# A change to a kernel

A Trainium2 kernel in raw Bass. Each change is traced through the code before it is run; then its result is given, and at the end why.

## The inputs

From the reference program:

~~~python
kernel_name = 'mk_seq_postln_d1_jaxref_r8_557d6e'
~~~

The reference program's inputs, by name, type and shape:

~~~text
L0_attn_x: float32 [8, 512, 128]
L0_attn_Wq: float32 [128, 128]
L0_attn_Wk: float32 [128, 64]
L0_attn_Wv: float32 [128, 64]
L0_attn_Wo: float32 [128, 128]
L0_attn_lambda_q1: float32 [4]
L0_attn_lambda_k1: float32 [4]
L0_attn_lambda_q2: float32 [4]
L0_attn_lambda_k2: float32 [4]
L0_attn_rms_w: float32 [8]
L0_ffn_router_w: float32 [128, 8]
L0_ffn_router_b: float32 [8]
L0_ffn_w1: float32 [8, 128, 1024]
L0_ffn_w2: float32 [8, 512, 128]
~~~

## The kernel

This version passes the check below. Parts that the changes do not touch are left out, as marked.

~~~python
import math
from contextlib import ExitStack
import numpy as np
import concourse.bass as bass
from concourse import mybir
F32 = mybir.dt.float32
BF16 = mybir.dt.bfloat16
U32 = mybir.dt.uint32
I32 = mybir.dt.int32
ALU = mybir.AluOpType
ACT = mybir.ActivationFunctionType
AX = mybir.AxisListType
B, T, E = 8, 512, 128
P = 128
H, KVH = 16, 8
HD = E // H // 2
NI = T // P
NX = 8
FFN = 512
NF = FFN // P
LAMBDA_INIT = 0.8 - 0.6 * math.exp(-0.3 * 12)
RMS_EPS, LN_EPS = 1e-6, 1e-5
MASKED = -1e30
BIG = 3e38
MINUS_ONES = float(np.uint32(0xBF80BF80).view(np.float32))
Q_PART = [0, 0, 0, 1, 1, 2]
K_PART = [0, 1, 2, 0, 1, 0]
TERMS = len(Q_PART)
L = 64
NB = T // L
KROWS = TERMS * HD
MAXROWS = 3
VW = 2 * HD + 1
SUPER = KVH // 2
NS = B * SUPER
CH = [0, 8, 1, 7, 2, 6, 3, 5, 4]
NC = len(CH)
NU = 2 * NC
LAG = 2
PHASES = NS + LAG
STEPS = [(0, 1), (2, 3), (3, 2), (4, 5), (5, 4), (6, 7), (7, 6), (8, 8)]
PIECES = [(0, 0, 256), (0, 256, T), (2, 448, T), (1, 64, 288), (1, 288, T), (4, 384, T), (3, 128, T), (5, 192, T),
          (6, 320, T), (7, 256, T)]
PV_AT = {3: [0], 5: [1, 2], 6: [3], 7: [4, 5], 8: [6]}
PV_TAIL_AT = {0: [7], 1: [8, 9]}
NPV = len(PIECES)
WARM_WAIT = 46
WARM = [[3, 3, 0, 3, 3, 3, 3, 3, 5], [3, 3, 0, 3, 3, 3, 3, 3, 3], [3, 3, 1]]
NEWTON = 15
FLOOR = 2 * HD * RMS_EPS
SLOT = 256
NSLOT = B * T // SLOT + NX - 1
NTILE = B * T // P
PAD = T + SLOT
REGION = B * T + PAD
GROUP_BATCH = [B - 3, B - 2, B - 1]
FULL = [-((NX * (SLOT - 1) - T * (b + 1)) // SLOT) for b in GROUP_BATCH[:2]]
COUNT = [FULL[0], FULL[1] - FULL[0], NSLOT - FULL[1]]
FIRST = [0, FULL[0], FULL[1]]
BLOCKS = B * T // P + NX - 1 - 2 * FULL[1]
SHORT = 2 * COUNT[2] - BLOCKS
PAIRS = COUNT[2] - SHORT
ORDER = list(range(COUNT[2]))
COLUMN = list(range(FIRST[2])) + [FIRST[2] + i for i in ORDER]
WIDE = [2] * FIRST[2] + [2 if i < PAIRS else 1 for i in ORDER]
def before(j, steps):
    return sum(steps(i) for i in range(j))
def ln_before(j):
    return before(j, lambda i: 2 + 3 * WIDE[i])
def norm_before(j):
    return before(j, lambda i: WIDE[i])
def roots_before(j):
    return before(j, lambda i: 1 + WIDE[i])
def outs_before(j, par):
    return before(j, lambda i: 16 * WIDE[i] if i % 2 == par else 0)
SORTED_ROWS = NX * REGION + PAD
RING = 4
WRING = 10
LAST = NSLOT - 2
XW = E + 2
PAIR_USES = [(2, "turn_max", 1), (4, "turn_ot", 3)]
BATCH_USES = [(2, "q", -4), (2, "k", -3), (2, "v", -2)]
FOR_DVE = ("wo", "router", "rank")
CHAIN = {"turn_attn": (8, 6), "wo": (9, 6), "norm": (10, 1), "turn_x1": (10, 6), "router": (11, 2),
         "chances": (11, 6), "rank": (12, 1), "sort": (12, 3)}
CHAIN_SHORT = {"turn_attn": (8, 2), "wo": (8, 4), "norm": (8, 5), "turn_x1": (9, 1), "router": (9, 3),
               "chances": (9, 4), "rank": (9, 6), "sort": (9, 7)}
CHAIN_USES = ["turn_attn", "wo", "turn_x1", "router", "rank"]
TAIL = [("turn_ot", NS - 1)] + [(name, B - 1) for name in CHAIN_USES]
TAIL_NO = {use: n for n, use in enumerate(TAIL)}
CHAIN_GROUP = {**CHAIN, "rank": (12, 2), "sort": (12, 6)}
JOBS = {"guess": (7, 8, 3), "stats": (9, 14, 6), "choose": (11, 6, 8), "chance": (12, 0, 2),
        "place": (12, 4, 3)}
JOBS_SHORT = {"stats": (8, 9), "choose": (9, 7), "chance": (9, 12), "place": (9, 13)}
def jobs_at(g, u):
    for b in range(B - 1):
        for name, (lag, first, steps) in JOBS.items():
            if b == B - 3 and name == "place":
                first = 8
            if b == B - 2 and name in JOBS_SHORT:
                lag, first = JOBS_SHORT[name]
                if (SUPER * b + lag, first) == (g, u):
                    for k in range(steps):
                        yield name, b, k
            else:
                k = (g - SUPER * b - lag) * NU + u - first
                if 0 <= k < steps:
                    yield name, b, k
def chain_at(name, g, t):
    for b in range(B - 1):
        lag, slot = {B - 3: CHAIN_GROUP, B - 2: CHAIN_SHORT}.get(b, CHAIN)[name]
        if (SUPER * b + lag, slot) == (g, t):
            return b
    return None
def uses(g, t):
    found = []
    for slot, name, lag in PAIR_USES:
        if slot == t and 0 <= g - lag < NS and (name, g - lag) not in TAIL_NO:
            found.append((name, g - lag))
    for slot, name, lag in BATCH_USES:
# ... lines 121 to 128 left out
def rings():
    nat, st, nat_out, st_out = {}, {}, 0, 0
    nat_at, st_at = [], []
    for g in range(PHASES):
        for t in range(NC):
            if g < NS:
                for u in (2 * t, 2 * t + 1):
                    nat["max", g, u] = len(nat_at)
                    nat_out += 1
                    nat_at.append(nat_out)
            if 0 <= g - LAG < NS:
                for u in (2 * t, 2 * t + 1):
                    st["exp", g - LAG, u] = len(st_at)
# ... lines 142 to 153 left out
NAT_NO, ST_NO, NAT_OUT, ST_OUT = rings()
NAT_RING, ST_RING = 3, 4
def build(nc, xT, x, wq, wv, wo, lam, rms, router_w, router_b, w12, c_rope, c_sign, c_ident, c_mask, c_tri, c_iota,
          c_rows, c_pad, out):
    with ExitStack() as ctx:
        def sb(name, shape, dt=F32):
            return ctx.enter_context(nc.sbuf_tensor(name, shape, dt))
        def bank(name, width=512):
            return ctx.enter_context(nc.psum_tensor(name, [P, width], F32))
        def sem(name):
            return ctx.enter_context(nc.semaphore(name))
        qk_parts = nc.dram_tensor("qk_parts", (B, 2, TERMS, HD // 2, 2, SUPER * 2, 4, T), BF16).ap()
        max_rows = nc.dram_tensor("max_rows", (NS, 2, 3, 2, 2, NB, L), BF16).ap()
        x_sorted = nc.dram_tensor("x_sorted", (SORTED_ROWS, XW), F32).ap()
# ... lines 168 to 183 left out
        lam_d = sb("lam_d", [P, 4])
# ... lines 185 to 191 left out
        xr = sb("xr", [P, 4, T])
        rot = sb("rot", [P, 2, T])
# ... lines 194 to 230 left out
        BT = [P, NI, NX]
        logit = sb("logit", BT)
        less = sb("less", BT)
        chance = sb("chance", BT)
        coded = sb("coded", BT)
        chosen = sb("chosen", [P, 2, NI, NX], BF16)
# ... lines 237 to 244 left out
        NG = max(COUNT)
# ... lines 246 to 265 left out
        NL = COUNT[2]
# ... lines 267 to 282 left out
        XS = RING * SLOT // P * XW
        wbuf = sb("wbuf", [P, RING, 3 * FFN])
        xr_flat = xr[:, :, :].rearrange("p i t -> p (i t)")
        xs = xr_flat[:, 0:XS].rearrange("p (n a d) -> p n a d", n=RING, a=SLOT // P)
        xst = xr_flat[:, XS:XS + 2 * SLOT].rearrange("p (n t) -> p n t", n=2)
# ... lines 288 to 307 left out
        s_const = sem("s_const")
        s_kminus = sem("s_kminus")
        s_xt = sem("s_xt")
        s_xn = sem("s_xn")
        s_half = sem("s_half")
        s_mzero = sem("s_mzero")
        s_vzero = sem("s_vzero")
        s_lam = sem("s_lam")
        s_lexp = sem("s_lexp")
        s_won = sem("s_won")
        s_first = sem("s_first")
        s_xr = sem("s_xr")
        s_swap = sem("s_swap")
        s_rot = sem("s_rot")
        s_split = [sem("s_split_q"), sem("s_split_k")]
        s_written = [sem("s_written_q"), sem("s_written_k")]
        s_vaug = sem("s_vaug")
        s_qd = [sem(f"s_qd{i}") for i in range(SUPER)]
        s_kd = [sem(f"s_kd{i}") for i in range(SUPER)]
        s_nat = sem("s_nat")
        s_nfree = sem("s_nfree")
        s_mt = sem("s_mt")
        s_msp = sem("s_msp")
        s_mw = sem("s_mw")
        s_mrow = [sem(f"s_mrow{i}") for i in range(SUPER)]
# ... lines 333 to 374 left out
        RT_STEPS = 12
        def wait(eng, s, n):
            if not isinstance(n, int) or n > 0:
                eng.wait_ge(s, n)
        def nat_wait(eng, no):
            if no >= NAT_RING:
                eng.wait_ge(s_nfree, NAT_OUT[no - NAT_RING])
        def st_wait(eng, no):
            if no >= ST_RING:
                eng.wait_ge(s_sfree, ST_OUT[no - ST_RING])
        def place(name, n):
            if (name, n) in TAIL_NO:
                return pv_b, s_tail, TAIL_NO[name, n], s_tfree
            if name in FOR_DVE:
                return nat_b[NAT_NO[name, n] % NAT_RING], s_nat, NAT_NO[name, n], s_nfree
            return st_b[ST_NO[name, n] % ST_RING], s_st, ST_NO[name, n], s_sfree
        def emptied(eng, name, n):
            if (name, n) in TAIL_NO:
                eng.wait_ge(s_tfree, TAIL_NO[name, n] + 1)
            elif name in FOR_DVE:
                eng.wait_ge(s_nfree, NAT_OUT[NAT_NO[name, n]])
            else:
                eng.wait_ge(s_sfree, ST_OUT[ST_NO[name, n]])
        def batch_of(g, lag):
            b = (g - lag) // SUPER
            return b if (g - lag) % SUPER == 0 and 0 <= b < B else None
        def over(a, shape, axis):
            return a.unsqueeze(axis).to_broadcast(shape)
# ... lines 403 to 414 left out
        ALL_CONST = 16 * len(consts)
        TERMS_OF = [sorted(enumerate(parts_of), key=lambda of: of[1]) for parts_of in (Q_PART, K_PART)]
        PART_DONE = [1, 3, 4]
        ROPE_ORDER, ROPE_BANK = [0, 2, 1, 3], [2, 3, 5, 6, 7, 4]
        def rotated(bn, a):
            return 6 * (bn - 1) + 3 * a
        def write_part(eng, bn, a, only, done=None):
            wait(eng, s_split[a], 4 * bn + PART_DONE[only])
            for term, part in TERMS_OF[a]:
                if part == only:
                    eng.dma_start(qk_parts[bn, a, term].rearrange("d f x w t -> (d f x w) t"),
                                  parts[:, a, part, :]).then_inc(done or s_written[a], 16)
        def write_parts(eng, bn, a):
            for part in range(len(PART_DONE)):
                write_part(eng, bn, a, part)
        def group_of(s, r):
            return L * (s % SUPER // 2) + L // 2 * r
        def load_rows(eng, dst, s, a, done):
            for r in range(2):
                lo = group_of(s, r)
                eng.dma_start(dst[lo:lo + KROWS, s % 2].rearrange("p v j t -> p (v j t)"),
                              qk_parts[s // SUPER, a, :, :, :, 2 * (s % SUPER) + r].rearrange("m d f w t -> (m d f) (w t)"))\
                    .then_inc(done, 16)
        STORED = 16 * TERMS
        EARLY = 16 * K_PART.count(0)
        def written(a, batches):
            return STORED * batches - (EARLY if a and batches else 0)
        LOADED = 16 * 2
        MAXED = 16 * 2
        @block.sync
        def _(sp):
            def max_out(s):
                wait(sp, s_sfree, ST_OUT[ST_NO["turn_max", s]])
                for j in range(2):
                    sp.dma_start(max_rows[s, :, :, :, j].rearrange("r k v q l -> (r k v) q l"),
                                 mturn[:, L * j:L * j + L]).then_inc(s_mw, 16)
            def max_in(s):
                wait(sp, s_mw, 32 * (s + 1))
                for r in range(2):
                    lo = group_of(s, r) + KROWS
                    sp.dma_start(qd[lo:lo + MAXROWS, s % 2].rearrange("p v j t -> p (v j t)"),
                                 max_rows[s, r].rearrange("k v j q l -> k (v j q l)")).then_inc(s_mrow[s % SUPER], 16)
            sp.dma_start(xt_s[:, :], xT[:, 0]).then_inc(s_xt, 16)
            def swap(bn, a):
                wait(sp, s_sfree, ST_OUT[ST_NO["qk"[a], bn]])
                for half in range(2):
                    lo, other = P // 2 * half, P // 2 * (1 - half)
                    sp.dma_start(xr[lo:lo + P // 2, 2 * a + 1, :], rot[other:other + P // 2, a, :]).then_inc(s_swap, 16)
            def operands(s):
                b, q = s // SUPER, s % SUPER
                if s >= SUPER:
                    wait(sp, s_st, ST_NO["exp", s - SUPER, NU - 1] + 1)
                for a, dst, done in ((1, kd, s_kd), (0, qd, s_qd)):
                    if s or a:
                        wait(sp, s_written[a], written(a, b + 1))
                        load_rows(sp, dst, s, a, done[q])
            sp.dma_start(bits[:, :, :], c_mask).then_inc(s_bits, 16)
            write_parts(sp, 0, 0)
            write_part(sp, 0, 1, 2)
            sp.wait_ge(s_kminus, 1)
            sp.wait_ge(s_early, EARLY)
            operands(0)
            sp.wait_ge(s_first, 3)
            sp.dma_start(xt_s[:, :], xT[:, 1]).then_inc(s_xt, 16)
            for g in range(PHASES):
                if g == 2:
                    sp.dma_start(x_sorted[NX * REGION:SORTED_ROWS, :], c_pad).then_inc(s_spare, 16)
                if g + 1 < NS:
                    operands(g + 1)
                if 0 <= g - 1 < NS:
                    max_out(g - 1)
                for a in range(2):
                    if batch_of(g, a - 4):
                        swap(batch_of(g, a - 4), a)
                if 0 <= g - 1 < NS:
                    max_in(g - 1)
                for a in range(2):
                    if batch_of(g, a - 3):
                        write_parts(sp, batch_of(g, a - 3), a)
                b = batch_of(g, -2)
                if b and b + 1 < B:
                    wait(sp, s_sfree, ST_OUT[ST_NO["v", b]])
                    sp.dma_start(xt_s[:, :], xT[:, b + 1]).then_inc(s_xt, 16)
                for b in range(B - 1):
                    if g == SUPER * b + (CHAIN_SHORT if b == B - 2 else CHAIN)["wo"][0] + 1:
                        emptied(sp, "wo", b)
                        sp.dma_start(xn[:, :, :], x[(b + 1) * T:(b + 2) * T, :].rearrange("(i p) d -> p i d", p=P))\
                            .then_inc(s_xn, 16)
            def weights(j):
                if j in FIRST:
                    sp.wait_ge(s_es, FIRST.index(j) + 1)
                if j == RING:
                    sp.wait_ge(s_pv, NPV * NS)
                wait(sp, s_y, j - WRING + 1)
                c = COLUMN[j]
                row = sp.value_load(es_i[0:1, c:c + 1], min_val=0, max_val=(NX - 1) * P)
                sp.dma_start(w_slots[j % WRING], w12[bass.ds(row, P), :]).then_inc(s_wg[j % WRING], 16)
            AHEAD = {RING: list(range(RING, FIRST[2])), FIRST[2]: [FIRST[2]]}
# ... lines 513 to 545 left out
        def _(pe):
            def nat_bank(s, u):
                return nat_b[NAT_NO["max", s, u] % NAT_RING]
            def st_bank(s, u):
                return st_b[ST_NO["exp", s, u] % ST_RING]
            def mask(bk, lo, h, wide, table, first, step, cols, start):
                for c in range(2):
                    pe.matmul(bk[L * c:L * c + L, :].rearrange("p (n t) -> p n t", t=L)[:, first:first + step * (wide - 1) + 1:step, cols],
                              unit_h[lo:lo + L // 2, h, :], table[lo:lo + L // 2, h, 0:wide, cols],
                              start=start, stop=True, skip_group_check=not start)
            def nat_mask(s, u):
                i = CH[u // 2]
                bk, lo = nat_bank(s, u), group_of(s, u % 2)
                first, step, wide = (NB - 1 - i, i, 2) if 0 < i < NB else (NB - 1, 1, 1)
                mask(bk, lo, 0, wide, mask_h, first, step, slice(0, L), True)
                mask(bk, lo, 1, wide, mask_h, first, step, slice(L // 2, L), False)
            def nat_part(s, u, second):
                i = CH[u // 2]
                bk, lo, wa = nat_bank(s, u), group_of(s, u % 2), L * (NB - i)
                n, cols, keys = (i - 1, slice(wa, T), T - wa) if second else (NB - 1 - i, slice(0, wa), wa)
                for c in range(2):
                    m = pe.matmul(bk[L * c:L * c + L, cols], qd[lo:lo + KROWS, s % 2, second, c, L * n:L * n + L],
                                  kd[lo:lo + KROWS, s % 2, second, c, 0:keys],
                                  start=False, stop=True, skip_group_check=True)
                return m
            def st_mask(s, u):
                i = CH[u // 2]
                bk, lo = st_bank(s, u), group_of(s, 1 - u % 2)
                step, wide = (NB - i, 2) if 0 < i < NB else (NB, 1)
                mask(bk, lo, 1, wide, turned_h, 0, step, slice(0, L), True)
                mask(bk, lo, 0, wide, turned_h, 0, step, slice(0, L // 2), False)
            def st_part(s, u, second):
                i = CH[u // 2]
                bk, lo, wa = st_bank(s, u), group_of(s, 1 - u % 2), L * (NB - i)
                n, cols, queries = (NB - i, slice(wa, T), slice(wa, T)) if second else (i, slice(0, wa), slice(L * i, T))
                for c in range(2):
                    m = pe.matmul(bk[L * c:L * c + L, cols],
                                  kd[lo:lo + KROWS + MAXROWS, s % 2, second, c, L * n:L * n + L],
                                  qd[lo:lo + KROWS + MAXROWS, s % 2, second, c, queries],
                                  start=False, stop=True, skip_group_check=True)
                return m
# ... lines 587 to 630 left out
            def project_first(a, bk):
                wait(pe, s_xr, 2)
                for c in range(4):
                    lo, f = 32 * c, c % 2
                    pe.matmul(bk[lo:lo + 32, :], wq_s[:, 2 * a, lo:lo + 32], xr[:, 2 * f, :], start=True, stop=False)
                wait(pe, s_xr, 4)
                wait(pe, s_sign, 16 + a + 1)
                for c in range(4):
                    lo, f = 32 * c, c % 2
                    m = pe.matmul(bk[lo:lo + 32, :], wq_s[:, 2 * a + 1, lo:lo + 32], xr[:, 2 * f + 1, :], start=False,
                                  stop=True)
                return m
            def project_v(bk):
                for i in range(NI):
                    m = pe.matmul(bk[:, L * i:L * i + L], xt_s[:, i * P:(i + 1) * P], wv_s[:, :], start=True, stop=True)
                return m
# ... lines 647 to 703 left out
            def warm(n):
                for _ in range(n):
                    pe.matmul(pv_b[:, :], ident_b, bits[:, 2:6, :].rearrange("p h t -> p (h t)"), start=True, stop=True)
# ... lines 707 to 735 left out
            def turn_x(j):
                k, n = j // RING, j % RING
                if j == 0:
                    wait(pe, s_sfree, ST_OUT[-1])
                wait(pe, s_xs[n], 16 * (k + 1))
                wait(pe, s_xst, j)
                for a in range(WIDE[j]):
                    m = pe.transpose(banks[4][:, a * P:(a + 1) * P], xs[:, n, a, 0:E], ident[:, :])
                m.then_inc(s_xturn, 1)
# ... lines 745 to 759 left out
            def down(j):
                n = j % RING
                wait(pe, s_u, NF * (j + 1))
                if j >= 2:
                    wait(pe, s_ln, ln_before(j - 2) + 1 + WIDE[j - 2])
                for a in range(WIDE[j]):
                    for f in range(NF):
                        m = pe.matmul(banks[5 + n % 2][:, a * P:(a + 1) * P],
                                      u_s[:, n % 2, f, a * P:(a + 1) * P],
                                      w_slots[j % WRING][:, 2 * FFN + f * P:2 * FFN + (f + 1) * P],
                                      start=f == 0, stop=f == NF - 1)
                m.then_inc(s_y, 1)
# ... lines 772 to 805 left out
        def _(act):
# ... lines 807 to 810 left out
            def exp(s, u):
                pos, r = u // 2, 1 - u % 2
                no = ST_NO["exp", s, u]
                wait(act, s_st, no + 1)
                if s:
                    piece = max(n for n in range(NPV) if pos in STEPS[PIECES[n][0]])
                    wait(act, s_pv, NPV * (s - 1) + piece + 1)
                nc.scalar.activation(prob[:, pos, r, :], st_b[no % ST_RING][:, :], ACT.Exp,
                                     scale=HD ** -0.5).then_inc(s_sfree, 1)
            def take_v(src, bn, done):
                for j in range(2):
                    for h in range(2):
                        nc.scalar.activation(v_aug[L * j:L * j + L, bn % 2, :, h:NB:2, VW * j:VW * j + 2 * HD],
                                             src[L * h:L * h + L, 0:NI * L]
                                             .rearrange("p (i k v) -> p k i v", k=KVH, v=2 * HD),
                                             ACT.Copy).then_inc(done, 1)
            def take(name, n):
                if name in FOR_DVE:
                    return
                bk, done, no, free = place(name, n)
                wait(act, done, no + 1)
                if name == "v":
                    wait(act, s_pv, NPV * SUPER * (n - 1))
                    take_v(bk, n, s_sfree)
                    return
                if name == "turn_max":
                    wait(act, s_mw, 32 * n)
                    dst, src = mturn[:, :], bk[0:96, 0:P // 2].bitcast(BF16)
                elif name == "turn_ot":
                    q = n % SUPER
                    if q == 0 and n:
                        wait(act, s_post, 4 * (n // SUPER - 1) + 1)
                    dst = on_s[:, :, 2 * q:2 * q + 2, :, :].rearrange("p i k r c -> p i (k r) c")
                    src = bk[:, :].rearrange("p (i t c) -> p i t c", i=NI, t=4)[:, :, :, 0:2 * VW]
                elif name == "turn_attn":
                    if n:
                        emptied(act, "wo", n - 1)
                    dst, src = dt_s[:, :], bk[:, :]
                elif name in "qk":
                    a = "qk".index(name)
                    wait(act, s_split[a], 4 * n)
                    dst, src = rot[:, a, :], bk[:, :]
                else:
                    if n:
                        emptied(act, "router", n - 1)
                    dst, src = x1t[:, :], bk[:, :]
                nc.scalar.activation(dst, src, ACT.Copy).then_inc(free, 1)
            def chances(b):
                wait(act, s_rt, RT_STEPS * b + 2)
                wait(act, s_rt, RT_STEPS * (b - 1) + 9)
                nc.scalar.activation(chance[:, :, :].rearrange("p i e -> p (i e)"),
                                     less[:, :, :].rearrange("p i e -> p (i e)"), ACT.Exp).then_inc(s_rexp, 1)
            def take_ot(s):
                wait(act, s_pv, NPV * (s + 1))
                nc.scalar.activation(ot[:, :], pv_b[:, :], ACT.Copy).then_inc(s_ot, 1)
            def part(a, k):
                if k == 0:
                    wait(act, s_first, a + 1)
                wait(act, s_split[a], 2 * k)
                nc.scalar.activation(parts[:, a, k, :], (banks[a][:, :], rest[:, a, :])[k], ACT.Copy)\
                    .then_inc(s_split[a], 1)
            for i in range(2):
                wait(act, s_spread, 4 + i + 1)
                nc.scalar.activation(rope[:, i, :], banks[ROPE_BANK[4 + i]][:, :], ACT.Copy).then_inc(s_rows, 1)
            for a in range(2):
                for k in range(2):
                    part(a, k)
            write_part(act, 0, 1, 1)
            act.wait_ge(s_first, 3)
            act.wait_ge(s_vzero, 3)
            take_v(banks[4], 0, s_vaug)
            wait(act, s_written[0], STORED)
            load_rows(act, qd, 0, 0, s_qd[0])
            act.wait_ge(s_qd[0], LOADED)
            for dst, src in consts:
                nc.scalar.dma_start(dst, src).then_inc(s_const, 16)
            nc.scalar.dma_start(xn[:, :, :], x[0:T, :].rearrange("(i p) d -> p i d", p=P)).then_inc(s_xn, 16)
            act.wait_ge(s_lam, 2)
            nc.scalar.activation(lam_d[:, 2:4], lam_d[:, 0:2], ACT.Exp).then_inc(s_lexp, 1)
            for g in range(PHASES):
                for t in range(NC):
                    if t == 2 and 0 <= g - LAG - 1 < NS:
                        take_ot(g - LAG - 1)
                    if 0 <= g - LAG < NS:
                        exp(g - LAG, 2 * t)
                        exp(g - LAG, 2 * t + 1)
                    for name, n in uses(g, t):
                        take(name, n)
                    b = chain_at("chances", g, t)
                    if b is not None:
                        chances(b)
            def normalise(j):
                n = j % RING
                wait(act, s_rs2, roots_before(j + 1))
                wait(act, s_outs[n % 2], outs_before(j, j % 2))
                for a in range(WIDE[j]):
                    nc.scalar.activation(ynorm[:, n % 2, a, :], ymix[:, n % 2, a, :], ACT.Identity,
                                         bias=shift2[:, n % 2, a:a + 1],
                                         scale=rstd2[:, n % 2, a:a + 1]).then_inc(s_norm, 1)
            def take_x(j):
                wait(act, s_xturn, j + 1)
                wait(act, s_h, NF * (j - 1))
                nc.scalar.copy(xst[:, j % 2, 0:P * WIDE[j]], banks[4][:, 0:P * WIDE[j]]).then_inc(s_xst, 1)
            def silu(j):
                for f in range(NF):
                    if (j, f) == (3, 2):
                        normalise(0)
                    if (j, f) == (3, NF - 1):
                        chances(B - 1)
                    wait(act, s_h, NF * j + f + 1)
                    wait(act, s_u, NF * (j - 1) + f + 1)
                    nc.scalar.activation(sa[:, f, 0:P * WIDE[j]], banks[f][:, 0:P * WIDE[j]], ACT.Silu).then_inc(s_silu, 1)
            take_ot(NS - 1)
            take("turn_ot", NS - 1)
            silu(0)
            take_x(1)
# ... lines 927 to 947 left out
        def _(pool):
            pool.memset(half[:, :], -0.5).then_inc(s_half, 1)
            pool.memset(kd[:, :, :, :, :].rearrange("p n v j t -> p (n v j t)").bitcast(F32), MINUS_ONES)\
                .then_inc(s_kminus, 1)
            pool.memset(v_aug[:, :, :, :, :].rearrange("p b k n v -> p (b k n v)"), 0.0).then_inc(s_vzero, 1)
            for j in range(2):
                pool.wait_ge(s_vzero, j + 1)
                pool.memset(v_aug[L * j:L * j + L, :, :, :, VW * j + 2 * HD:VW * j + VW]
                            .rearrange("p b k n v -> p (b k n) v"), 1.0).then_inc(s_vzero, 1)
            def rotate(bn, a):
                n = rotated(bn, a)
                wait(pool, s_sfree, ST_OUT[ST_NO["qk"[a], bn]])
                nc.gpsimd.tensor_tensor(xr[:, 2 * a, :], rot[:, a, :], rope[:, 0, :], ALU.mult).then_inc(s_rot, 1)
                wait(pool, s_swap, 32 * (2 * (bn - 1) + a + 1))
                nc.gpsimd.tensor_tensor(xr[:, 2 * a + 1, :], xr[:, 2 * a + 1, :], rope[:, 1, :], ALU.mult).then_inc(s_rot, 1)
                wait(pool, s_rot, n + 2)
                nc.gpsimd.tensor_tensor(rot[:, a, :], xr[:, 2 * a, :], xr[:, 2 * a + 1, :], ALU.add).then_inc(s_rot, 1)
            def split(bn, a, k):
                wait(pool, s_split[a], 4 * bn + k)
                if k == 0:
                    wait(pool, s_rot, rotated(bn, a) + 3)
                if k != 1:
                    wait(pool, s_written[a], written(a, bn))
                if a and k == 0 and bn == 1:
                    pool.wait_ge(s_early, EARLY)
                if k == 0:
                    m = nc.gpsimd.tensor_copy(parts[:, a, 0, :], rot[:, a, :])
                elif k == 1:
                    m = nc.gpsimd.tensor_tensor(rest[:, a, :], rot[:, a, :], parts[:, a, 0, :], ALU.subtract)
                elif k == 2:
                    m = nc.gpsimd.tensor_copy(parts[:, a, 1, :], rest[:, a, :])
# ... lines 979 to 981 left out
            def split_max(s):
# ... lines 983 to 985 left out
                if s:
                    wait(pool, s_sfree, ST_OUT[ST_NO["turn_max", s - 1]])
                nc.gpsimd.tensor_copy(msplit[:, :, 0, :], src).then_inc(s_msp, 1)
                wait(pool, s_msp, n + 1)
# ... lines 990 to 995 left out
            NH = NI * KVH * 2
            values = on_s[:, :, :, :, :].rearrange("p i k r (j v) -> p (i k r) j v", v=VW)
            heads = at[:, :, :].rearrange("p (n j) v -> p n j v", j=2)
            def over_total(b):
                emptied(pool, "turn_ot", SUPER * b + SUPER - 1)
                if b == 0:
                    pool.wait_ge(s_lam, 3)
                wait(pool, s_post, 4 * b)
                nc.gpsimd.tensor_scalar(low[:, :], values[:, :, 0, 2 * HD], lam_n[:, 0:1], None, ALU.mult)\
# ... lines 1005 to 1013 left out
            def difference(b):
                wait(pool, s_post, 4 * b + 1)
                wait(pool, s_low, 2 * b + 2)
                nc.gpsimd.tensor_tensor(dif[:, :, :], heads[:, :, 0, :], heads[:, :, 1, :], ALU.add).then_inc(s_post, 1)
                wait(pool, s_floor, 3 * b + 1)
                nc.gpsimd.tensor_tensor(floor[:, :], both[:, :], both[:, :], ALU.mult).then_inc(s_floor, 1)
                wait(pool, s_floor, 3 * b + 2)
                nc.gpsimd.tensor_scalar(floor[:, :], floor[:, :], FLOOR, None, ALU.mult).then_inc(s_floor, 1)
# ... lines 1022 to 1034 left out
            def inverse_root(b):
                n = NEWTON * b
                for k in range(3):
                    m = n + 3 + 4 * k
                    wait(pool, s_newton, m)
                    nc.gpsimd.tensor_tensor(ny[:, :], rinv[:, :], rinv[:, :], ALU.mult).then_inc(s_newton, 1)
                    wait(pool, s_newton, m + 1)
                    nc.gpsimd.tensor_tensor(ny[:, :], ny[:, :], nv[:, :], ALU.mult).then_inc(s_newton, 1)
                    wait(pool, s_newton, m + 2)
                    nc.gpsimd.tensor_scalar(ny[:, :], ny[:, :], 1.5, None, ALU.add).then_inc(s_newton, 1)
                    wait(pool, s_newton, m + 3)
                    nc.gpsimd.tensor_tensor(rinv[:, :], rinv[:, :], ny[:, :], ALU.mult).then_inc(s_newton, 1)
            def rms_norm(b):
                wait(pool, s_newton, NEWTON * (b + 1))
                wait(pool, s_post, 4 * b + 3)
                if b:
                    wait(pool, s_sfree, ST_OUT[ST_NO["turn_attn", b - 1]])
                nc.gpsimd.tensor_tensor(dn[:, :, :], dif[:, :, :],
                                        rinv[:, :].unsqueeze(2).to_broadcast([P, NH, 2 * HD]), ALU.mult)\
                    .then_inc(s_post, 1)
# ... lines 1055 to 1067 left out
            def sort(b):
                wait(pool, s_x1, NI * (b + 1))
                pool.wait_ge(s_zero, 3)
                wait(pool, s_rt, RT_STEPS * b + 10)
                wait(pool, s_pos, b + 1)
                if b == B - 1:
                    wait(pool, s_padded, 16 * NX)
                for n in range(NI * b, NI * b + NI):
                    nc.gpsimd.indirect_dma_start(out=x_sorted,
                                                 out_offset=bass.IndirectOffsetOnAxis(pos_u[:, n:n + 1], 0),
                                                 in_=x1_all[:, n, :], in_offset=None)\
                        .then_inc(s_scat[max(0, b - GROUP_BATCH[0])], 16)
# ... lines 1080 to 1115 left out
            def scatter(j):
                if j < LAST:
                    pool.wait_ge(s_norm, norm_before(j + 1))
                else:
                    pool.wait_ge(s_last, j - LAST + 1)
                for a in range(WIDE[j]):
                    nc.gpsimd.indirect_dma_start(out=out, out_offset=bass.IndirectOffsetOnAxis(row_u[:, j, a:a + 1], 0),
                                                 in_=ynorm[:, j % 2, a, :], in_offset=None)\
                        .then_inc(s_outs[j % 2], 16)
            def spread(j):
                par, w = j % 2, WIDE[j]
                pool.wait_ge(s_ln, ln_before(j + 1))
                wait(pool, s_norm, norm_before(j - 1))
                nc.gpsimd.tensor_tensor(rstd2[:, par, 0:w], var2[:, par, 0:w], half[:, 0:w], ALU.pow).then_inc(s_rs2, 1)
                if j >= LAST:
                    return
                pool.wait_ge(s_rs2, roots_before(j) + 1)
                for a in range(w):
                    nc.gpsimd.tensor_scalar(shift2[:, par, a:a + 1], bag2[:, par, a, 0:1], rstd2[:, par, a:a + 1],
                                            -1.0, ALU.mult, ALU.mult).then_inc(s_rs2, 1)
# ... lines 1136 to 1154 left out
        def _(dve):
            V = nc.vector
# ... lines 1157 to 1160 left out
            def first_rest(a, k):
                wait(dve, s_split[a], 2 * k + 1)
                src, dst = ((banks[a][:, :], rest[:, a, :]), (rest[:, a, :], parts[:, a, 2, :]))[k]
                V.tensor_tensor(dst, src, parts[:, a, k, :], ALU.subtract).then_inc(s_split[a], 1)
            dve.wait_ge(s_xt, 16)
            for a in range(2):
                for n in (2 * a, 2 * a + 1):
                    dve.wait_ge(s_spread, n + 1)
                    V.tensor_tensor(xr[:, ROPE_ORDER[n], :], xt_s[:, :], banks[ROPE_BANK[n]][:, :], ALU.mult)\
                        .then_inc(s_xr, 1)
                if a == 0:
                    dve.wait_ge(s_sign, 16)
                    dve.wait_ge(s_wq, 16)
                V.tensor_tensor(wq_s[:, 2 * a + 1, :], wq_s[:, 2 * a + 1, :], sign[:, :], ALU.mult)\
                    .then_inc(s_sign, 1)
            V.memset(mr[:, :, :, :, :].rearrange("p a r i n -> p (a r i n)"), -BIG).then_inc(s_mzero, 1)
            for a in range(2):
                for k in range(2):
                    first_rest(a, k)
            NH = NI * KVH * 2
            def head_constants():
                dve.wait_ge(s_const, ALL_CONST)
                V.tensor_tensor(lam_p[:, :, :], lam_s[:, 0:4:2, :], lam_s[:, 1:4:2, :], ALU.mult).then_inc(s_lam, 1)
                dve.wait_ge(s_lam, 1)
                V.tensor_reduce(lam_d[:, 0:2], lam_p[:, :, :], AX.X, ALU.add).then_inc(s_lam, 1)
                dve.wait_ge(s_lexp, 1)
                V.tensor_scalar(lam_n[:, :], lam_d[:, 3:4], lam_d[:, 2:3], -LAMBDA_INIT, ALU.subtract, ALU.add)\
                    .then_inc(s_lam, 1)
                V.tensor_scalar(rms_c[:, :], rms_s[:, :], (1.0 - LAMBDA_INIT) * math.sqrt(2 * HD), None, ALU.mult)\
                    .then_inc(s_lam, 1)
                dve.wait_ge(s_lam, 4)
                V.tensor_scalar(wo_n[:, :], wo_s[:, :], rms_c[:, 0:1], None, ALU.mult).then_inc(s_won, 1)
                V.tensor_copy(x1_all[:, :, E + 1].bitcast(U32), io_token).then_inc(s_zero, 1)
            def first_guess(b, k):
                n = NEWTON * b
                if k == 0:
                    wait(dve, s_ss, b + 1)
                    wait(dve, s_newton, n)
# ... lines 1199 to 1206 left out
            def row_max(s, u):
                no, i = NAT_NO["max", s, u], CH[u // 2]
                if u < 2:
                    wait(dve, s_mt, 2 * (s - 1))
                wait(dve, s_nat, no + 1)
                V.tensor_reduce(mr[:, s % 2, u % 2, i, i:i + NB],
                                nat_b[no % NAT_RING][:, :].rearrange("p (n t) -> p n t", t=L), AX.X, ALU.max)\
                    .then_inc(s_nfree, 1)
            def pair_max(s):
                wait(dve, s_nfree, NAT_OUT[NAT_NO["max", s, NU - 1]])
                wait(dve, s_msp, 4 * (s - 2) + 2)
                V.tensor_reduce(mt[:, s % 2, :, 0, ::-1], mr[:, s % 2, :, 0:NB, 0:NB], AX.X, ALU.max).then_inc(s_mt, 1)
                V.tensor_reduce(mt[:, s % 2, :, 1, :], mr[:, s % 2, :, 1:NC, NB:2 * NB], AX.X, ALU.max).then_inc(s_mt, 1)
            def take(name, n):
# ... lines 1221 to 1233 left out
                else:
                    if n in GROUP_BATCH:
                        V.tensor_copy(total[:, n - GROUP_BATCH[0], :], bk[:, NI * NX:NI * NX + NX]).then_inc(s_total, 1)
                    V.tensor_tensor(coded[:, :, :], bk[:, 0:NI * NX].rearrange("p (i e) -> p i e", i=NI),
                                    over(io_region, BT, 1), ALU.add).then_inc(free, 1)
            def stats(b, k):
                if k < NI:
                    emptied(dve, "wo", b)
                    V.bn_stats(bst[:, k, :], res[:, k, :]).then_inc(s_bn, 1)
                else:
                    wait(dve, s_bn, 8 * b + 4)
                    if k == NI:
                        dve.nop(nofuse=True)
                    for i in (2 * (k - NI), 2 * (k - NI) + 1):
                        V.bn_aggr(bag[:, i, :], bst[:, i, :]).then_inc(s_bn, 1)
            def choose(b, k):
                n, new = RT_STEPS * b, chosen[:, b % 2, :, :]
                wait(dve, s_rt, n + k)
# ... lines 1252 to 1272 left out
            def chance_of(b, k):
                wait(dve, s_rt, RT_STEPS * b + 8 + k)
                if k == 0:
                    wait(dve, s_rexp, b + 1)
                    V.tensor_reduce(rsum[:, :], chance[:, :, :], AX.X, ALU.add).then_inc(s_rt, 1)
                else:
                    V.reciprocal(x1_all[:, NI * b:NI * b + NI, E], rsum[:, :]).then_inc(s_rt, 1)
            def place_of(b, k):
                wait(dve, s_rt, RT_STEPS * b + 10 + k)
                if k == 0:
                    emptied(dve, "rank", b)
                    V.tensor_tensor(place_f[:, :, :], coded[:, :, :], chosen[:, b % 2, :, :], ALU.mult)\
                        .then_inc(s_rt, 1)
                elif k == 1:
                    V.tensor_reduce(pos_f[:, :], place_f[:, :, :], AX.X, ALU.add).then_inc(s_rt, 1)
                else:
                    V.tensor_copy(pos_u[:, NI * b:NI * b + NI], pos_f[:, :]).then_inc(s_pos, 1)
                    if b in GROUP_BATCH[:2]:
                        group(GROUP_BATCH.index(b))
            def job(name, b, k):
                if name == "guess":
                    first_guess(b, k)
                elif name == "stats":
                    stats(b, k)
                elif name == "choose":
                    choose(b, k)
                elif name == "chance":
                    chance_of(b, k)
                else:
                    place_of(b, k)
            group_steps = [0]
            def step(ins):
                group_steps[0] += 1
                ins.then_inc(s_group, 1)
                dve.wait_ge(s_group, group_steps[0])
            def rows_of_batch(b):
                wait(dve, s_x1, NI * b)
                wait(dve, s_rstd, 2 * b + 2)
                for i in range(NI):
                    V.tensor_scalar(x1_all[:, NI * b + i, 0:E], res[:, i, :], bag[:, i, 0:1], rstd[:, i:i + 1],
                                    ALU.subtract, ALU.mult).then_inc(s_x1, 1)
# ... lines 1314 to 1380 left out
            def valid_rows():
                n = COUNT[2]
                per, lanes = [P, n, NX], [P, n, SLOT // P]
                step(V.tensor_tensor(last[:, 0:NX], io_region, total[:, 2, :], ALU.add))
                step(V.tensor_tensor(dlast[:, :], last[:, 1:NX + 1], last[:, 0:NX], ALU.subtract))
                step(V.tensor_tensor(pm[:, 0:n, :], past[:, 0:n, :], over(dlast[:, :], per, 1), ALU.mult))
                step(V.tensor_reduce(sums[:, 0:n], pm[:, 0:n, :], AX.X, ALU.add))
                step(V.scalar_tensor_tensor(sums2[:, 0:n], sums[:, 0:n], last[:, 0:1], base_f[:, 0:n],
                                            ALU.add, ALU.subtract))
                V.tensor_tensor(valid[:, :, :], over(io_lane, lanes, 1), over(sums2[:, 0:n], lanes, 2), ALU.is_lt)\
                    .then_inc(s_valid, 1)
            dve.wait_ge(s_mzero, 3)
            for g in range(PHASES):
                for u in range(NU):
                    if g < NS:
                        row_max(g, u)
                    if u % 2:
                        for name, n in uses(g, u // 2):
                            take(name, n)
                    for name, b, k in jobs_at(g, u):
                        job(name, b, k)
                if g < NS:
                    pair_max(g)
                if g == 0:
                    head_constants()
            b7 = B - 1
            values = on_s[:, :, :, :, :].rearrange("p i k r (j v) -> p (i k r) j v", v=VW)
            heads = at[:, :, :].rearrange("p (n j) v -> p n j v", j=2)
            per_head = [P, NH, 2 * HD]
            def last_difference():
                emptied(dve, "turn_ot", NS - 1)
                wait(dve, s_post, 4 * b7)
                V.tensor_tensor(heads[:, :, 0, :], values[:, :, 0, 0:2 * HD], over(values[:, :, 1, 2 * HD], per_head, 2),
                                ALU.mult).then_inc(s_low, 1)
                V.scalar_tensor_tensor(heads[:, :, 1, :], values[:, :, 1, 0:2 * HD], lam_n[:, 0:1],
                                       over(values[:, :, 0, 2 * HD], per_head, 2), ALU.mult, ALU.mult).then_inc(s_post, 1)
                wait(dve, s_floor, 3 * b7)
# ... lines 1418 to 1427 left out
            def last_sum():
                wait(dve, s_post, 4 * b7 + 3)
                wait(dve, s_newton, NEWTON * b7)
                V.tensor_reduce(ss[:, :], sq[:, :, :], AX.X, ALU.add).then_inc(s_ss, 1)
# ... lines 1432 to 1456 left out
            def last_variance():
                wait(dve, s_bn, 8 * B)
                wait(dve, s_rstd, 2 * b7)
                V.tensor_scalar(vare[:, :], bag[:, :, 1], LN_EPS, None, ALU.add).then_inc(s_rstd, 1)
            def take_x(j):
                wait(dve, s_xturn, j + 1)
                wait(dve, s_h, NF * (j - 1))
                V.tensor_copy(xst[:, j % 2, 0:P * WIDE[j]], banks[4][:, 0:P * WIDE[j]]).then_inc(s_xst, 1)
# ... lines 1465 to 1488 left out
            def last_rows_out(j):
                par = j % 2
                wait(dve, s_rs2, roots_before(LAST) + j - LAST + 1)
                wait(dve, s_outs[par], outs_before(j, par))
                V.tensor_scalar(ynorm[:, par, 0, :], ymix[:, par, 0, :], bag2[:, par, 0, 0:1], rstd2[:, par, 0:1],
                                ALU.subtract, ALU.mult).then_inc(s_last, 1)
            def gate(j, blocks=range(NF), turn_next=True):
                for f in blocks:
                    if f == NF - 1 and turn_next and j + 1 < NSLOT:
                        take_x(j + 1)
                    wait(dve, s_silu, NF * j + f + 1)
                    if f == 0:
                        wait(dve, s_y, j - 1)
                    cols = P * WIDE[j]
                    V.tensor_tensor(u_s[:, j % 2, f, 0:cols], sa[:, f, 0:cols], banks[f][:, SLOT:SLOT + cols], ALU.mult)\
                        .then_inc(s_u, 1)
# ... lines 1505 to 1548 left out
def kernel(L0_attn_x, L0_attn_Wq, L0_attn_Wk, L0_attn_Wv, L0_attn_Wo, L0_attn_lambda_q1, L0_attn_lambda_k1,
# ... lines 1550 to 1573 left out
    to_rows = np.tile(np.concatenate([np.repeat(np.eye(4), P, 1)] + own, 1), (3, 1)).astype(ml_dtypes.bfloat16)
    before = (np.arange(P)[:, None] < np.arange(P)[None, :]).astype(f)
# ... lines 1576 to 1592 left out
    arrays = {
# ... lines 1594 to 1597 left out
        "rms": np.tile(np.asarray(L0_attn_rms_w), H)[:, None],
# ... lines 1599 to 1610 left out
    args = [nc.dram_tensor(k, v.shape, mybir.dt.from_np(v.dtype), kind="ExternalInput").ap()
            for k, v in arrays.items()]
    args.append(nc.dram_tensor("out_dram", (B * T + NSLOT * SLOT, E), F32, kind="ExternalOutput").ap())
# ... lines 1614 to 1617 left out
~~~

## The check

Each version is built for the chip and then run in the instruction-level simulator with its race detector on. The run must end, and the outputs must be finite and agree with the reference within bounds. A version can fail by a data race, a semaphore race, a deadlock, NaN or inf, wrong values, a read of memory that it has not written, or a refusal by the build. The simulator fills memory that was never written with NaN and refuses most reads of bytes that still belong to an earlier tile.

## Change 1, to the kernel above

~~~diff
--- before.py
+++ after.py
@@ -78,7 +78,7 @@
 WRING = 10
 LAST = NSLOT - 2
 XW = E + 2
-PAIR_USES = [(2, "turn_max", 1), (4, "turn_ot", 3)]
+PAIR_USES = [(4, "turn_max", 1), (4, "turn_ot", 3)]
 BATCH_USES = [(2, "q", -4), (2, "k", -3), (2, "v", -2)]
 FOR_DVE = ("wo", "router", "rank")
 CHAIN = {"turn_attn": (8, 6), "wo": (9, 6), "norm": (10, 1), "turn_x1": (10, 6), "router": (11, 2),
@@ -89,7 +89,7 @@
 TAIL = [("turn_ot", NS - 1)] + [(name, B - 1) for name in CHAIN_USES]
 TAIL_NO = {use: n for n, use in enumerate(TAIL)}
 CHAIN_GROUP = {**CHAIN, "rank": (12, 2), "sort": (12, 6)}
-JOBS = {"guess": (7, 8, 3), "stats": (9, 14, 6), "choose": (11, 6, 8), "chance": (12, 0, 2),
+JOBS = {"guess": (7, 8, 3), "stats": (9, 16, 6), "choose": (11, 6, 8), "chance": (12, 0, 2),
         "place": (12, 4, 3)}
 JOBS_SHORT = {"stats": (8, 9), "choose": (9, 7), "chance": (9, 12), "place": (9, 13)}
 def jobs_at(g, u):
@@ -481,12 +481,11 @@
                     sp.dma_start(x_sorted[NX * REGION:SORTED_ROWS, :], c_pad).then_inc(s_spare, 16)
                 if g + 1 < NS:
                     operands(g + 1)
-                if 0 <= g - 1 < NS:
-                    max_out(g - 1)
                 for a in range(2):
                     if batch_of(g, a - 4):
                         swap(batch_of(g, a - 4), a)
                 if 0 <= g - 1 < NS:
+                    max_out(g - 1)
                     max_in(g - 1)
                 for a in range(2):
                     if batch_of(g, a - 3):
@@ -885,8 +884,6 @@
             for dst, src in consts:
                 nc.scalar.dma_start(dst, src).then_inc(s_const, 16)
             nc.scalar.dma_start(xn[:, :, :], x[0:T, :].rearrange("(i p) d -> p i d", p=P)).then_inc(s_xn, 16)
-            act.wait_ge(s_lam, 2)
-            nc.scalar.activation(lam_d[:, 2:4], lam_d[:, 0:2], ACT.Exp).then_inc(s_lexp, 1)
             for g in range(PHASES):
                 for t in range(NC):
                     if t == 2 and 0 <= g - LAG - 1 < NS:
@@ -899,6 +896,9 @@
                     b = chain_at("chances", g, t)
                     if b is not None:
                         chances(b)
+                if g == 0:
+                    act.wait_ge(s_lam, 2)
+                    nc.scalar.activation(lam_d[:, 2:4], lam_d[:, 0:2], ACT.Exp).then_inc(s_lexp, 1)
             def normalise(j):
                 n = j % RING
                 wait(act, s_rs2, roots_before(j + 1))
@@ -1178,11 +1178,12 @@
                 for k in range(2):
                     first_rest(a, k)
             NH = NI * KVH * 2
-            def head_constants():
+            def lambda_sums():
                 dve.wait_ge(s_const, ALL_CONST)
                 V.tensor_tensor(lam_p[:, :, :], lam_s[:, 0:4:2, :], lam_s[:, 1:4:2, :], ALU.mult).then_inc(s_lam, 1)
                 dve.wait_ge(s_lam, 1)
                 V.tensor_reduce(lam_d[:, 0:2], lam_p[:, :, :], AX.X, ALU.add).then_inc(s_lam, 1)
+            def head_constants():
                 dve.wait_ge(s_lexp, 1)
                 V.tensor_scalar(lam_n[:, :], lam_d[:, 3:4], lam_d[:, 2:3], -LAMBDA_INIT, ALU.subtract, ALU.add)\
                     .then_inc(s_lam, 1)
@@ -1402,6 +1403,8 @@
                 if g < NS:
                     pair_max(g)
                 if g == 0:
+                    lambda_sums()
+                if g == 1:
                     head_constants()
             b7 = B - 1
             values = on_s[:, :, :, :, :].rearrange("p i k r (j v) -> p (i k r) j v", v=VW)
~~~

### Trace

1. Hunks in order.
 - `PAIR_USES`: `turn_max` moves from slot 2 to slot 4 of phase s+1. This alters `ST_NO`/`ST_OUT`, so the `st_b` bank of each use and the targets on `s_sfree`.
 - `JOBS["stats"]`: first step u=14 becomes u=16. It touches `bst`, `bag`, `s_bn`.
 - SP: `max_out(g-1)` now follows `swap`. It touches `mturn`, `max_rows`, `s_mw`, and `rot`/`xr`, `s_swap`.
 - ACT: the `lam_d` Exp, with its wait on `s_lam` 2, moves from before the loop to the end of phase 0.
 - DVE: `lambda_sums` runs after phase 0 and `head_constants` after phase 1. They touch `lam_p`, `lam_d`, `lam_n`, `rms_c`, `wo_n` and column E+1 of `x1_all`.

2. Ring numbering at the first trips. The numbers come from `rings()` (partly left out), and ACT walks the same `uses(g, t)`. Phase 0 holds only q(1) at slot 2, number 0. Phase 1 formerly held turn_max(0) as 1 and k(1) as 2; now k(1) is 1 at slot 2 and turn_max(0) is 2 at slot 4. Phase 2 begins exp(0,0) as 3. ACT takes exps first and then uses, so k precedes turn_max there as well. `place` finds bank, `s_st` and `s_sfree` by name from one table, so the two sides shift together. The PE loop in `scores` is left out; its slot choice cannot be checked.

3. Could k(1) now overwrite a start-up bank too early? Numbers below `ST_RING`=4 get no `st_wait`, and k(1) takes the bank that turn_max(0) had. turn_max(0) likely followed `s_msp`, a chain through Pool and DVE `pair_max(0)`, in which the printed lines show no completion of ACT's `take_v(banks[4], 0, s_vaug)`. So the old order did not visibly guard that bank through turn_max either; the guard has to be a start-up wait in left-out PE lines. The bank assignment is also left out. This stays a residual risk without a printed failure.

4. Later trips: phase g=10. Slot 4 on ACT is exp(8,8), exp(8,9), turn_max(9), turn_ot(7). Does turn_ot have its data? `take_ot(7)` is issued at t=2 of phase 10, before slot 4, and signals `s_ot`. For turn_max(9), ACT waits `s_mw` 32*9, which max_out(0..8) supply; SP issues max_out(8) in phase 9, after turn_max(8) at slot 4 of phase 9. No cycle appears. Overwriting `mturn` is covered by that same wait.

5. Do the maxima arrive for their user? Exp pair 9 runs in phase 11. SP in phase 10 waits turn_max(9), sends two DMAs (+32), waits `32 * (s + 1)` = 320, then issues `max_in(9)` onto `s_mrow[1]`. Nothing in slots 2 to 4 of phase 10 uses row 9: the exps there belong to pair 8. The rows of `qd` it writes had their last reader in pair 5, and `operands(9)` waited for the last exp of pair 5. Pool's `split_max(s)` waits on turn_max(s-1) and works on a `pair_max(s)` that comes at the end of phase s, so two slots more do not close a loop.

6. SP order with `swap`. For g=4, swap(2,0) waits for q(2)'s `s_sfree` at slot 2; then max_out(3) waits for turn_max(3) at slot 4. The q take waits `s_split[0]` 8, earlier batch work only. Did the former max_out give `swap` an order it needs? That wait was an earlier count on the same ACT-driven `s_sfree` than q's count, so q's own wait covers it. For g=1, swap(1,1) likewise waits on k(1). `write_parts` still follows `max_in`, and `operands(g+1)` for batch b uses parts written phases before; batch 1's k parts are written at g=2 and needed at g=3.

7. Last trip: g=32 takes turn_max(31) at slot 4, and PHASES=34 leaves phase 33 for its exps. In the same slot sit turn_ot(29) and `wo` of batch 6 (`CHAIN_SHORT` (8,4)). turn_max(31) needs `pair_max(31)` from phase 31, and `wo` needs turn_attn from slot 2. DVE takes `wo` at u=9 and then runs `stats(6,0)` at u=9, in that order in the loop. `turn_x(0)` waits `ST_OUT[-1]`, which still bounds the last use.

8. `stats` with first=16, b=0: NU=18, so k=0,1 at g=9 u=16,17; k=2..5 at g=10 u=0..3. `wo` is taken at slot 6, u=13 of phase 9, before all of them. k=4 waits `s_bn` 4, the four bn_stats, and the nop stays before the aggregation. Could "norm" at (10,1) on Pool stall the loop? Its body is left out, but if it waits for `s_bn` 8, DVE supplies that at u=3, needing only nat banks of slots 0 and 1. PE's turn_max(9), which needs Pool, is now at slot 4, later than these. turn_x1 is at slot 6, after both. Batch 5 ends at g=30 u=3, before batch 6 begins at g=32; `s_bn` targets 8b+4 remain in batch order.

9. The removed early ACT wait. It formerly held phase-0 ACT work behind DVE's end of phase 0. What runs earlier now? Exps begin at g=2 and k at g=1, so only q(1), which writes `rot[:,0,:]`. It waits `s_st` and `s_split[0]` 4, the latter completing part/rest of batch 0. Its followers write `xr`: Pool `rotate` and SP `swap` wait for q's `s_sfree`. The old readers of `xr`, `project_first` on PE, precede q's matmuls, and the Trainium skill says matmuls complete in program order; DVE's writes of `xr` reached PE through `s_xr`. Pool's `split` further waits `s_written[0]` 96 before it rewrites `parts`. `rope` was written by ACT earlier, and its queue is strict FIFO by the Trainium skill. No new unordered access appears.

10. The lambda chain: DVE end of phase 0 waits `ALL_CONST`, raises `s_lam` to 1, waits for it, raises 2. ACT at the end of its phase 0 waits 2, writes `lam_d[:, 2:4]`, raises `s_lexp`. DVE reaches `s_lexp` only at the end of phase 1. Can ACT's wait block DVE's phase 0? That phase needs nat banks only; q(1) is taken by ACT at t=2, before the wait, and ring numbers 1 to 3 need no release. No cycle. All `s_lam` increments are on DVE, and 3 comes only after `s_lexp`, so the wait for 2 is met by one set.

11. Consumers of the later constants: Pool `over_total(0)` waits `s_lam` 3 and follows turn_ot(3) at g=6; `wo` first runs at g=9; `sort` waits `s_zero` 3 at g=12. `head_constants` still issues after DVE's own `ALL_CONST` wait, so `rms_s`, `wo_s` and `io_token` are loaded.

12. Weighing. No printed line yields a race, a cycle or an early read. The riskiest new access is turn_max's two-slot-later delivery into `qd` before pair s's exps, closed by `max_in` in phase s+1 and the `s_mw`/`s_mrow` counts. Residual risk lies in left-out PE and Pool code: the start-up bank guard for ring number 1 and any fixed slot. The forecast is a pass.

Verdict before the run: it passes the check (chance of passing: 82 in 100).

### Result

The version failed with a semaphore race.

~~~text
SemaphoreRace: SP (I-88) increments semaphore 120:s_swap from 32 to 48 and is not ordered after Pool (I-16979)'s wait for it >= 32, which can be met by SP (I-79) (incremented it to 16), SP (I-80) (incremented it to 32) and also by SP (I-80) (incremented it to 32) and this update: on hardware the wait may pass after either.
~~~

## Trying a fix

The message sets an SP increment of `s_swap` from 32 to 48 against a Pool wait for at least 32. Each `swap` adds 32 by two DMAs: `swap(1,0)` supplies I-79 and I-80 (16, 32), and I-88 is the first DMA of `swap(1,1)`. Pool's wait is `32 * (2 * (bn - 1) + a + 1)` in `rotate(1,0)`. Nothing makes `swap(1,1)` follow that wait or both completions of `swap(1,0)`: it waits only for k(1) on ACT. Formerly `max_out(0)` stood before it and waited for `turn_max(0)`, which needs Pool's `split_max(0)`, likely behind that rotation. Moving `max_out` below `swap` lost this. The repair must order each swap after the preceding rotation's swap wait. A wait on `s_rot` inside `swap` supplies that for every batch and keeps the new order; `swap(2,1)` and its successors have the same exposure.

~~~diff
--- before.py
+++ after.py
@@ -458,4 +458,5 @@
             def swap(bn, a):
                 wait(sp, s_sfree, ST_OUT[ST_NO["qk"[a], bn]])
+                wait(sp, s_rot, rotated(bn, a) - 1)
                 for half in range(2):
                     lo, other = P // 2 * half, P // 2 * (1 - half)
~~~

For `swap(1,1)` the target is 2, the second multiply of `rotate(1,0)`, issued behind its `s_swap` wait. The third `s_rot` increment follows Pool's own wait for 2, so the new wait is not ambiguous. `swap(1,0)` gets -1 and no wait. The awaited rotation needs only swaps already issued, and later `max_out` calls do not feed it, so no cycle is visible. The risk left is another order lost by the later `turn_max`, in left-out lines. Chance of passing: 79 in 100.

The patched version passed the check.

The run confirms that the wait on `s_rot` removes the race; the patched version was not run on a chip. The patch cures the fault and keeps the new order, but SP now waits for Pool's q multiply before it issues a k swap. "its successors have the same exposure" is too wide: `swap(3, 0)` follows `write_parts(sp, 2, 1)`, so for q the wait adds nothing. "The repair must order each swap after the preceding rotation's swap wait" is too strict: ordering it after both completions of the preceding swap would also do. "later `max_out` calls do not feed it" rests on left-out Pool lines.

## Why change 1 failed

The rule comes from the message: a wait must not be open to increments that it does not mean. "Moving `max_out` below `swap` lost this" is only half of it. Before the change `turn_max(0)` also preceded k(1) on `s_sfree`, so k's own wait reached it; the move and the renumbering together removed the order. That `turn_max(0)` came after the wait in `rotate(1,0)` is inferred, since the Pool and PE loops are left out.

The Trainium skill's DMA page says engines post their +1s independently and that DMAs in flight sharing a semaphore can satisfy a wait early. A chip could then multiply stale `xr[:, 1, :]` (not run; the odds depend on timing).

The trace in hindsight. Step 6 went wrong. It asked whether the former `max_out` gave `swap` an order it needs, and answered that this wait was "an earlier count on the same ACT-driven `s_sfree` than q's count, so q's own wait covers it", then "For g=1, swap(1,1) likewise waits on k(1)". That holds only for the old numbering. Step 2 had itself found k(1) as 1 and turn_max(0) as 2, so k's wait no longer reaches turn_max(0).

Step 6 asked about order for data and never ran the `s_swap` counts. Step 3 had named the lost chain, "`s_msp`, a chain through Pool", but tested it only for a PSUM bank. Step 12's "No printed line yields a race" is therefore false. The trace's other counts checked here (320 in step 5, 8 in step 6, 34 phases in step 7) recount correctly.

To carry over. When a wait is moved past DMA issues, or a ring use is renumbered behind another, list each semaphore that several transfers share. For each intermediate wait on it, name the chain that orders the next increment after that wait, or after the increments that the wait counts.
